# Windowed edge-aggregation block: row gathers, window scatter-adds and index preparation rescheduled across GpSimd and the Vector engine

A Trainium2 kernel in raw Bass, reviewed for correctness before it was run.

## The reference

~~~python
import numpy as np
import jax
import jax.numpy as jnp
def _softmax(x, axis=-1):
    return jax.nn.softmax(x, axis=axis)
def _gelu(x):
    return jax.nn.gelu(x, approximate=True)
def _silu(x):
    return jax.nn.silu(x)
def _sigmoid(x):
    return jax.nn.sigmoid(x)
def _layernorm(x, axis=-1, eps=1e-05):
    m = jnp.mean(x, axis=axis, keepdims=True)
    v = jnp.var(x, axis=axis, keepdims=True)
    return (x - m) / jnp.sqrt(v + eps)
def _scatter_add(tgt, idx, src, axis=0):
    return tgt.at[idx].add(src)
def _segment_sum(src, seg, n):
    return jax.ops.segment_sum(src, seg, n)
kernel_name = 'mk_gps_d1_gnn_r8_841c73'
def setup_inputs(seed: int=0):
    np.random.seed(seed)
    _w = jnp.asarray
    def _rec_inputs():
        import jax
        import jax.numpy as jnp
        _gk = jax.random.key(seed)
        x = -0.0006008 + 1.001 * jax.random.normal(jax.random.fold_in(_gk, 1), (6250, 256), jnp.float32)
        src = jax.random.randint(jax.random.fold_in(_gk, 2), (100000,), 0, 6250, jnp.int32)
        dst = jax.random.randint(jax.random.fold_in(_gk, 3), (100000,), 0, 6250, jnp.int32)
        _o = jnp.argsort(dst, stable=True)
        src = src[_o]
        dst = dst[_o]
        return (x, src, dst)
    x, src, dst = _rec_inputs()
    def _L0_gnn_setup():
        import jax, jax.numpy as jnp
        import numpy as np
        N_NODES = 1250
        N_EDGES = 40000
        D_IN = 256
        D_OUT = 256
        NEG_SLOPE = 0.2
        key = jax.random.key(seed)
        ks = jax.random.split(key, 8)
        feature = jax.random.normal(ks[0], (N_NODES, D_IN), dtype=jnp.float32)
        src = jax.random.randint(ks[1], (N_EDGES,), 0, N_NODES, dtype=jnp.int32)
        dst = jax.random.randint(ks[2], (N_EDGES,), 0, N_NODES, dtype=jnp.int32)
        s = 1.0 / np.sqrt(D_IN)
        W_s = jax.random.normal(ks[3], (D_OUT, D_IN), dtype=jnp.float32) * s
        W_t = jax.random.normal(ks[4], (D_OUT, D_IN), dtype=jnp.float32) * s
        W_attn = jax.random.normal(ks[5], (1, D_OUT), dtype=jnp.float32) * (1.0 / np.sqrt(D_OUT))
        W_fc = jax.random.normal(ks[6], (D_OUT, D_IN), dtype=jnp.float32) * s
        b_fc = jnp.zeros((D_OUT,), dtype=jnp.float32)
        return {'feature': feature, 'src': src, 'dst': dst, 'W_s': W_s, 'W_t': W_t, 'W_attn': W_attn, 'W_fc': W_fc, 'b_fc': b_fc}
    _L0_gnn_all = _L0_gnn_setup()
    _L0_gnn_in = {k: v for k, v in _L0_gnn_all.items() if k in ('W_s', 'W_t', 'W_attn', 'W_fc', 'b_fc')}
    del _L0_gnn_all
    def _L0_mix_setup():
        import jax, jax.numpy as jnp
        import numpy as np
        HEADS, DIM_HEAD = (8, 64)
        EPS = 1e-05
        def instance_norm(t):
            mu = jnp.mean(t, axis=-1, keepdims=True)
            var = jnp.mean((t - mu) ** 2, axis=-1, keepdims=True)
            return (t - mu) * jax.lax.rsqrt(var + EPS)
        key = jax.random.key(seed)
        k1, k2, k3, k4 = jax.random.split(key, 4)
        B, N, D = (8, 1024, 256)
        inner = HEADS * DIM_HEAD
        x = jax.random.normal(k1, (B, N, D), jnp.float32)
        w_qkv = jax.random.normal(k2, (3 * inner, D), jnp.float32) / np.sqrt(D).astype(np.float32)
        w_out = jax.random.normal(k3, (D, inner), jnp.float32) / np.sqrt(inner).astype(np.float32)
        b_out = 0.01 * jax.random.normal(k4, (D,), jnp.float32)
        return {'x': x, 'w_qkv': w_qkv, 'w_out': w_out, 'b_out': b_out}
    _L0_mix_all = _L0_mix_setup()
    _L0_mix_in = {k: v for k, v in _L0_mix_all.items() if k in ('w_qkv', 'w_out', 'b_out')}
    del _L0_mix_all
    def _L0_ffn_setup():
        import math
        import jax, jax.numpy as jnp
        import numpy as np
        CAPACITY_FACTOR = 1.25
        key = jax.random.key(seed)
        ks = jax.random.split(key, 5)
        B, L, D, F, E = (8, 1024, 256, 1024, 8)
        h = jax.random.normal(ks[0], (B, L, D), dtype=jnp.float32)
        gate_w = jax.random.normal(ks[1], (D, E), dtype=jnp.float32) * 0.02
        gate_b = jnp.zeros((E,), dtype=jnp.float32)
        w1 = jax.random.normal(ks[2], (E, D, F), dtype=jnp.float32) * (1.0 / math.sqrt(D))
        b1 = jnp.zeros((E, F), dtype=jnp.float32)
        w2 = jax.random.normal(ks[3], (E, F, D), dtype=jnp.float32) * (1.0 / math.sqrt(F))
        b2 = jnp.zeros((E, D), dtype=jnp.float32)
        return {'h': h, 'gate_w': gate_w, 'gate_b': gate_b, 'w1': w1, 'b1': b1, 'w2': w2, 'b2': b2}
    _L0_ffn_all = _L0_ffn_setup()
    _L0_ffn_in = {k: v for k, v in _L0_ffn_all.items() if k in ('gate_w', 'gate_b', 'w1', 'b1', 'w2', 'b2')}
    del _L0_ffn_all
    return {'x': x, 'src': src, 'dst': dst, 'L0_gnn_W_s': _L0_gnn_in['W_s'], 'L0_gnn_W_t': _L0_gnn_in['W_t'], 'L0_gnn_W_attn': _L0_gnn_in['W_attn'], 'L0_gnn_W_fc': _L0_gnn_in['W_fc'], 'L0_gnn_b_fc': _L0_gnn_in['b_fc'], 'L0_mix_w_qkv': _L0_mix_in['w_qkv'], 'L0_mix_w_out': _L0_mix_in['w_out'], 'L0_mix_b_out': _L0_mix_in['b_out'], 'L0_ffn_gate_w': _L0_ffn_in['gate_w'], 'L0_ffn_gate_b': _L0_ffn_in['gate_b'], 'L0_ffn_w1': _L0_ffn_in['w1'], 'L0_ffn_b1': _L0_ffn_in['b1'], 'L0_ffn_w2': _L0_ffn_in['w2'], 'L0_ffn_b2': _L0_ffn_in['b2']}
def reference(x, src, dst, L0_gnn_W_s, L0_gnn_W_t, L0_gnn_W_attn, L0_gnn_W_fc, L0_gnn_b_fc, L0_mix_w_qkv, L0_mix_w_out, L0_mix_b_out, L0_ffn_gate_w, L0_ffn_gate_b, L0_ffn_w1, L0_ffn_b1, L0_ffn_w2, L0_ffn_b2):
    import jax
    import jax.numpy as jnp
    def _L0_gnn_ref(feature, src, dst, W_s, W_t, W_attn, W_fc, b_fc):
        import jax, jax.numpy as jnp
        import numpy as np
        N_NODES = 1250
        N_EDGES = 40000
        D_IN = 256
        D_OUT = 256
        NEG_SLOPE = 0.2
        n = feature.shape[0]
        proj_s = feature @ W_s.T
        proj_t = feature @ W_t.T
        z = proj_s[src] + proj_t[dst]
        z = jnp.where(z >= 0, z, NEG_SLOPE * z)
        e = (z @ W_attn.T)[:, 0]
        m = jax.ops.segment_max(e, src, num_segments=n)
        m = jnp.where(jnp.isfinite(m), m, 0.0)
        e_exp = jnp.exp(e - m[src])
        denom = jax.ops.segment_sum(e_exp, src, num_segments=n)
        alpha = e_exp / denom[src]
        msg = feature[src] * alpha[:, None]
        agg = jax.ops.segment_sum(msg, dst, num_segments=n)
        return agg @ W_fc.T + b_fc
    def _L0_mix_ref(x, w_qkv, w_out, b_out):
        import jax, jax.numpy as jnp
        import numpy as np
        HEADS, DIM_HEAD = (8, 64)
        EPS = 1e-05
        def instance_norm(t):
            mu = jnp.mean(t, axis=-1, keepdims=True)
            var = jnp.mean((t - mu) ** 2, axis=-1, keepdims=True)
            return (t - mu) * jax.lax.rsqrt(var + EPS)
        B, N, _ = x.shape
        H, Dh = (HEADS, DIM_HEAD)
        qkv = jnp.einsum('bnd,ed->bne', x, w_qkv)
        q, k, v = jnp.split(qkv, 3, axis=-1)
        def to_heads(t):
            return t.reshape(B, N, H, Dh).transpose(0, 2, 1, 3)
        q, k, v = (to_heads(q), to_heads(k), to_heads(v))
        k = instance_norm(k)
        v = instance_norm(v)
        dots = jnp.einsum('bhnd,bhne->bhde', k, v)
        out = jnp.einsum('bhnd,bhde->bhne', q, dots) / N
        out = out.transpose(0, 2, 1, 3).reshape(B, N, H * Dh)
        return jnp.einsum('bne,de->bnd', out, w_out) + b_out
    def _L0_ffn_ref(h, gate_w, gate_b, w1, b1, w2, b2):
        import math
        import jax, jax.numpy as jnp
        import numpy as np
        CAPACITY_FACTOR = 1.25
        B, L, D = h.shape
        E = gate_w.shape[1]
        T = B * L
        C = max(1, math.ceil(CAPACITY_FACTOR * T / E))
        x = h.reshape(T, D)
        logits = x @ gate_w + gate_b
        probs = jax.nn.softmax(logits, axis=-1)
        idx = jnp.argmax(probs, axis=-1)
        prb = jnp.take_along_axis(probs, idx[:, None], axis=1)[:, 0]
        one_hot = jax.nn.one_hot(idx, E, dtype=jnp.float32)
        pos = (jnp.cumsum(one_hot, axis=0) * one_hot).sum(-1).astype(jnp.int32) - 1
        kept = pos < C
        pos_safe = jnp.where(kept, pos, C)
        buf = jnp.zeros((E, C, D), dtype=h.dtype).at[idx, pos_safe].set(x, mode='drop')
        hmid = jax.nn.relu(jnp.einsum('ecd,edf->ecf', buf, w1) + b1[:, None, :])
        ybuf = jnp.einsum('ecf,efd->ecd', hmid, w2) + b2[:, None, :]
        pos_g = jnp.minimum(pos, C - 1)
        y_tok = ybuf[idx, pos_g] * (prb * kept)[:, None]
        y = y_tok.reshape(B, L, D)
        y = jnp.nan_to_num(y, nan=0.0, posinf=10000.0, neginf=-10000.0)
        return y
    xn = _layernorm(x, axis=-1)
    x = x + _L0_gnn_ref(xn, src, dst, L0_gnn_W_s, L0_gnn_W_t, L0_gnn_W_attn, L0_gnn_W_fc, L0_gnn_b_fc) + _L0_mix_ref(xn[None], L0_mix_w_qkv, L0_mix_w_out, L0_mix_b_out)[0]
    x = x + _L0_ffn_ref(_layernorm(x, axis=-1)[None], L0_ffn_gate_w, L0_ffn_gate_b, L0_ffn_w1, L0_ffn_b1, L0_ffn_w2, L0_ffn_b2)[0]
    return x
_drawn_inputs = setup_inputs
def setup_inputs(seed=0):
    import zlib
    import numpy as np
    out = dict(_drawn_inputs(seed))
    spreads = {'L0_gnn_b_fc': (0.0, 0.1),
     'L0_ffn_gate_b': (0.0, 0.1),
     'L0_ffn_b1': (0.0, 0.723),
     'L0_ffn_b2': (0.0, 0.51)}
    factors = {'L0_mix_b_out': 4.961}
    for name, (base, spread) in spreads.items():
        noise = np.random.default_rng([zlib.crc32(name.encode()), seed]).standard_normal(out[name].shape)
        drawn = base * np.exp(spread * noise) if base else spread * noise
        out[name] = jnp.asarray(drawn.astype(out[name].dtype))
    for name, factor in factors.items():
        out[name] = (out[name] * factor).astype(out[name].dtype)
    return out
~~~

## The kernel before

This version passed the check below.

Parts that the change does not touch are left out, as marked.

~~~python
import concourse.bass as bass
from concourse import mybir
from contextlib import ExitStack
F32 = mybir.dt.float32
I32 = mybir.dt.int32
ALU = mybir.AluOpType
ACT = mybir.ActivationFunctionType
AX = mybir.AxisListType
P = 128
FLOAT_MAX = 3.4028234663852886e38
BIG = 1.0e30
LN_EPS = 1e-5
SLOPE = 0.2
class Steps:
    def __init__(self, eng, sem):
        self.eng, self.sem, self.base, self.n = eng, sem, 0, 0
    def enter(self, i, first, per_pass):
        self.start, self.per_pass = self.base + self.n, per_pass
        self.base, self.n = self.start + (i - first) * per_pass, 0
    def leave(self, passes):
        assert self.n == self.per_pass, (self.n, self.per_pass)
        self.base, self.n = self.start + passes * self.per_pass, 0
# ... lines 23 to 25 left out
    def wait(self, but=0):
        self.eng.wait_ge(self.sem, self.base + self.n - but)
    def hold(self, past):
        hold(self.eng, self.sem, self.base + self.n, past)
    def then(self, ins):
# ... lines 31 to 38 left out
RSQRT_STEPS = 10
def wait(eng, sem, value):
    if not isinstance(value, int) or value > 0:
        eng.wait_ge(sem, value)
def hold(eng, sem, value, held):
    if not isinstance(value, int) or value > 0:
        eng.wait_ge(sem, value)
        eng.sem_inc(held, 1)
def at(v, t):
    if isinstance(t, int):
        return v[:, t, :]
    return v[:, bass.ds(t, 1), :].rearrange("p a c -> p (a c)")
def span(t, n):
    return slice(t, t + n) if isinstance(t, int) else bass.ds(t, n)
def graph_transformer_kernel(nc, x, src, dst, W_s, W_t, W_attn, W_fc, b_fc, w_qkv, w_out, b_out,
                             gate_w, gate_b, w1, b1, w2, b2, out):
    N, D = x.shape
    E = src.shape[0]
    NT = (N + P - 1) // P
    NP = NT * P
    TAIL = N - (NT - 1) * P
    PAD_NODE = NP - 1
    HALF = 8
    PASS = 2 * HALF
    PASSES = (E + P * PASS - 1) // (P * PASS)
    ET = PASSES * PASS
    HALVES = 2 * PASSES
    EC = ET + PASS
    FULL_B = E // (P * P)
    FULL_T = E // P - FULL_B * P
    REST = E % P
    ZW = D + 2
    HEADS, DH = 8, 64
    INNER = HEADS * DH
    PAIRS = INNER // P
    NE, _, F = w1.shape
    FT = F // P
    CAP = max(1, -(-5 * N // (4 * NE)))
    CT = (CAP + P - 1) // P
    SLOTS = CT * P
    DC = D // P
    TABW = 3 * NT
    ROWW = D + 2
    ACCS = 4
    ACC_ROWS = NP + P
    assert DC == 2 and NT == PASSES
    proj_s = nc.dram_tensor("proj_s", (NP, ZW), F32, kind="Internal").ap()
    proj_t = nc.dram_tensor("proj_t", (NP, ZW), F32, kind="Internal").ap()
    node_rows = nc.dram_tensor("node_rows", (NP, ROWW), F32, kind="Internal").ap()
    edge_rows = nc.dram_tensor("edge_rows", (2, ET * P), F32, kind="Internal").ap()
    acc = [nc.dram_tensor(f"acc{a}", (ACC_ROWS, D), F32, kind="Internal").ap() for a in range(ACCS)]
    moe_in = nc.dram_tensor("moe_in", (NE * SLOTS + NP, D), F32, kind="Internal").ap()
    moe_out = nc.dram_tensor("moe_out", (NE * SLOTS, D), F32, kind="Internal").ap()
    with ExitStack() as ctx:
        def sb(name, shape, dt=F32):
            return ctx.enter_context(nc.sbuf_tensor(name, shape, dt))
        def sem(name):
            return ctx.enter_context(nc.semaphore(name))
        s_held = sem("held")
        psum = ctx.enter_context(nc.psum_tensor("psum", [P, 8, 512], F32))
# ... lines 99 to 184 left out
        LOADS = 12
# ... lines 186 to 189 left out
        FIRST = len(jobs)
# ... lines 191 to 196 left out
        GROUPS = len(jobs) // 4
        dve = Steps(nc.vector, s_dve)
        with nc.Block() as block:
# ... lines 200 to 252 left out
            def _(v):
# ... lines 254 to 329 left out
                dve.then(v.tensor_tensor(misfit[0:HALVES, :], extremes[0:HALVES, 1:2], extremes[0:HALVES, 0:1], ALU.subtract))
                v.tensor_scalar(misfit[0:HALVES, :], misfit[0:HALVES, :], P - 0.5, None, ALU.is_gt).then_inc(s_ends, 1)
                v.tensor_scalar(diagonal[0:HALVES, :], ident[0:HALVES, 0:HALVES], extremes[0:HALVES, 0:1], None, ALU.mult).then_inc(s_ends, 1)
                v.wait_ge(s_base, 1)
                dve.done(v.memset(win_rows[:, HALVES:], 0))
# ... lines 335 to 351 left out
            def _(pe):
# ... lines 353 to 405 left out
                for c in range(DC):
                    pe.matmul(psum[:, 3, HALVES + 1 + c:HALVES + 2 + c], attn[0:1, c * P:(c + 1) * P], ones[0:1, 0:1], start=True, stop=True)
                pe.matmul(psum[:, 3, HALVES:HALVES + 1], ones[0:HALVES, :], misfit[0:HALVES, :], start=True, stop=True).then_inc(s_base, 1)
            @block.scalar
            def _(act):
# ... lines 411 to 494 left out
        Z_BANK = (0, 1, 2, 7)
        APART = 2.0 ** 100
# ... lines 497 to 503 left out
        with nc.Block() as block:
            @block.gpsimd
            def _(g):
# ... lines 507 to 521 left out
                with g.Else():
                    def half(i, h):
                        k = 2 * i + h
                        hold(g, s_idx, k + 1, s_held)
                        LAG = HALF // 2
                        def first(u):
                            g.indirect_dma_start(z[:, HALF * h + u, :], None, proj_s, bass.IndirectOffsetOnAxis(
                                ap=idx[h][:, 0, u:u + 1], axis=0)).then_inc(s_zin1[u % LAG], 16)
                        def second(u):
                            hold(g, s_zin1[u % LAG], 16 * (2 * k + u // LAG + 1), s_held)
                            g.indirect_dma_start(z[:, HALF * h + u, :], None, proj_t, bass.IndirectOffsetOnAxis(
                                ap=idx[h][:, 1, u:u + 1], axis=0), compute_op=ALU.add).then_inc(s_zin[HALF * h + u], 16)
                        for u in range(LAG):
                            first(u)
# ... lines 536 to 544 left out
            def _(act):
                with act.If(windowed(act) > 0):
                    def fetch_sources(k):
                        hold(act, s_pen, HALF * k, s_held)
                        act.dma_start(src_row, edge_rows[0, span(k * HALF * P, HALF * P)].partition_broadcast(P)).then_inc(s_srcr, 16)
                    def penalties(i, h):
                        k = 2 * i + h
# ... lines 552 to 598 left out
                with act.Else():
                    def leaky(i, h, u):
                        T = PASS * i + HALF * h + u
# ... lines 602 to 633 left out
            def _(pe):
# ... lines 635 to 677 left out
                with pe.Else():
                    for b in range(4):
                        pe.matmul(psum[:, 4 + b, 0:2 * TABW], zeros[:, 0:P], zeros[:, 0:2 * TABW], start=True, stop=True).then_inc(s_tab, 1)
                    def half(i, h):
                        k = 2 * i + h
                        for u in range(HALF):
                            T = HALF * k + u
# ... lines 685 to 707 left out
            def _(v):
                with v.If(windowed(v) > 0):
                    dve = Steps(v, s_path2)
                    def indices(k, h):
                        dve.done(v.tensor_copy(w_win[h], win_rows[:, span(k, 1)]))
                        v.tensor_copy(w_idx[h], edges[:, 0, span(HALF * k, HALF)]).then_inc(s_idx, 1)
                    def sources(k, h):
                        v.tensor_scalar(neg_src[h], attr[:, 0, span(HALF * k, HALF)], -APART, None, ALU.mult).then_inc(s_neg, 1)
                    def hot(k):
                        wait(v, s_dstr, 16 * k + 16)
                        v.tensor_scalar(hot_T, dst_row, win_base[:, span(k, 1)], row_id[:, :], ALU.subtract, ALU.is_equal).then_inc(s_hotT, 1)
                    def table(c):
                        return psum[:, 5:7, 0:8 * NT].rearrange("p b (t c) -> p b t c", c=2 * NT)[:, :, :, c * NT:(c + 1) * NT]
# ... lines 721 to 753 left out
                    PER_MERGE = 7
                    def step(i, h, first=False, last=False, ending=False):
                        k = 2 * i + h
                        def next_score(u):
                            if not last:
                                weighted_sum(k + 1, 1 - h, u)
                        if not last:
                            hot(k + 1)
                        wait(v, s_tab, 2 * k - 2)
                        lo = attr[:, 2, span(HALF * k, HALF)].unsqueeze(2).to_broadcast([P, HALF, P])
                        hi = attr[:, 1, span(HALF * k, HALF)].unsqueeze(2).to_broadcast([P, HALF, NT])
                        dve.done(v.tensor_tensor(lo_w[h], lo, count[:, :].unsqueeze(1).to_broadcast([P, HALF, P]), ALU.is_equal))
                        wait(v, s_vexp, HALF * k)
# ... lines 767 to 769 left out
                        for u in range(HALF):
                            if u % 4 == 0:
                                hold(v, s_row, 2 * k + u // 4 + 1, s_held)
                            v.tensor_tensor_reduce(ttr_w[:, u, :], psum[:, 3 + u // 4, (u % 4) * P:(u % 4 + 1) * P], pen_w[:, u, :], 1.0, -3.0e38,
                                                   ALU.subtract, ALU.max, top_w[:, u:u + 1]).then_inc(s_top, 1)
                        dve.done(v.tensor_copy(score_all[:, span(HALF * k, HALF)], score_w[h]))
                        wait(v, s_top, HALF * k + HALF)
                        v.tensor_tensor(expo_w, score_w[h], top_w, ALU.subtract).then_inc(s_dif, 1)
                        dve.done(v.tensor_tensor(top_share, top_w, inv_count, ALU.mult))
                        if not ending:
                            wait(v, s_in[1 - h], 16 * (HALF + 1) * (i + 1 + h))
                            indices(k + 3, 1 - h)
                            sources(k + 2, h)
                        dve.wait()
# ... lines 784 to 787 left out
                        else:
                            merge(k - 1, next_score)
                        if not last:
                            wait(v, s_sc, HALF * k + 2 * HALF)
                        dve.wait()
                        wait(v, s_hot, k + 1)
                    PER_STEP = 3 + 1 + 1 + 1 + PER_MERGE
                    dve.then(v.tensor_scalar(attn_w, attn[:, :], 1.0 - SLOPE, None, ALU.mult))
                    indices(0, 0)
                    indices(1, 1)
                    sources(0, 0)
                    sources(1, 1)
                    hot(0)
                    wait(v, s_in[0], 16 * (HALF + 1))
                    indices(2, 0)
                    for u in range(HALF):
                        weighted_sum(0, 0, u)
# ... lines 805 to 813 left out
                    step(PASSES - 1, 1, last=True, ending=True)
                    merge(HALVES - 1, lambda u: None)
                    dve.wait()
                with v.Else():
                    dve = Steps(v, s_path2)
                    def prepare(i, h):
                        c = span(PASS * i + HALF * h, HALF)
                        dve.done(v.tensor_copy(at3[h], attr[:, :, c]))
                        v.tensor_copy(idx[h], edges[:, :, c]).then_inc(s_idx, 1)
                    def merge(k):
                        wait(v, s_ev, 4 * k + 4)
# ... lines 825 to 843 left out
                    MERGE = 12
                    def half(i, h):
                        k = 2 * i + h
                        for u in range(HALF):
                            T = HALF * k + u
# ... lines 849 to 858 left out
                        for u in range(HALF):
                            T = HALF * k + u
# ... lines 861 to 863 left out
                            dve.done(v.tensor_scalar(pen[:, u % 2, :], row[:, 0:P], at3[h][:, 0, u:u + 1], -BIG, ALU.not_equal, ALU.mult))
                            dve.hold(s_held)
                            v.tensor_tensor_reduce(ttr_out[:, u % 2, 0:P], row[:, P:2 * P], pen[:, u % 2, :], 1.0, -3.0e38, ALU.add, ALU.max,
                                                   top[:, u:u + 1]).then_inc(s_top, 1)
# ... lines 868 to 870 left out
                        dve.done(v.tensor_tensor(hi_hot[h][:, :, 0:NT], hot, top.unsqueeze(2).to_broadcast([P, HALF, NT]), ALU.mult))
                        dve.then(v.tensor_copy(score_all[:, span(HALF * k, HALF)], score[h]))
                        wait(v, s_exp, k + 1)
                        v.tensor_tensor(hi_hot[h][:, :, 2 * NT:3 * NT], hot, expo.unsqueeze(2).to_broadcast([P, HALF, NT]),
# ... lines 875 to 877 left out
                    PER = 2 * (MERGE + 2 + HALF + 2 + 1)
# ... lines 879 to 895 left out
            def _(sp):
# ... lines 897 to 899 left out
                with sp.If(windowed(sp) > 0):
                    def fetch(k):
                        sp.dma_start(dst_row, edge_rows[1, span(k * HALF * P, HALF * P)].partition_broadcast(P)).then_inc(s_dstr, 16)
                    fetch(0)
                    clear(acc[0][NT * P:ACC_ROWS, :])
                    clear(acc[1][(NT - 1) * P:ACC_ROWS, :])
                    clear(moe_in[NT * P:NE * SLOTS, :])
                    with sp.Fori(0, NT) as k:
                        hold(sp, s_hotT, k + 1, s_held)
                        fetch(k + 1)
                        clear(acc[0][span(k * P, P), :])
                        clear(moe_in[span(k * P, P), :])
                    with sp.Fori(0, HALVES - 1 - NT) as k:
                        hold(sp, s_hotT, k + NT + 1, s_held)
                        fetch(k + NT + 1)
                        clear(acc[1][span(k * P, P), :])
                    sp.wait_ge(s_zero, 16 * (3 + 2 * NT + HALVES - 1 - NT))
                with sp.Else():
                    for a in range(ACCS):
# ... lines 919 to 921 left out
        m = Arena()
        idx = [m.take(HALF).bitcast(I32) for _ in range(2)]
        dst_h = [m.take(HALF) for _ in range(2)]
        score_h = [m.take(HALF) for _ in range(2)]
        out_idx = [m.take(HALF).bitcast(I32) for _ in range(2)]
        rows = m.take(PASS, ROWW)
        msg = m.take(HALF, D)
        weight = m.take(2, 1)
# ... lines 930 to 932 left out
        earlier = m.take(HALF)
        away = m.take(HALF)
        x_tile = m.take(D)
        squares = m.take(2, INNER)
        k_sb = m.take(INNER)
        v_sb = m.take(INNER)
        var = m.take(2, HEADS)
        norm_kv = m.take(HEADS)
        inv_kv = m.take(HEADS)
        scratch = m.take(HEADS)
        trash = m.take(1)
        to_window = [m.take(1).bitcast(I32) for _ in range(2)]
        rel = [m.take(HALF) for _ in range(2)]
        wide_diff = m.take(HALF)
        wide_alpha = m.take(HALF)
        wide_picked = m.take(HALF, P)
        window = m.take(2, D)
        s_idx, s_mr = sem("row_indices_ready"), sem("max_rsum_stored")
        s_rows = [sem(f"rows_in{i}") for i in range(PASS)]
        s_acc = [sem(f"accumulated{a}") for a in range(ACCS)]
        s_dr, s_oi, s_w3, s_pick, s_m, s_msg = sem("dst_rows_broadcast"), sem("out_indices_ready"), sem("weights_done"), sem("picks_done"), sem("messages_ready"), sem("messages_copied")
        s_xt3, s_kv, s_sq, s_kc, s_nv, s_dots = sem("mix_x_ready"), sem("kv_ready"), sem("squares_done"), sem("keys_copied"), sem("values_ready"), sem("dots_added")
        s_red = sem("squares_summed")
        s_half, s_wacc = s_rows[0:2], s_acc[0:2]
        s_to, s_diff, s_wexp, s_win = sem("to_window_ready"), sem("differences_ready"), sem("window_weights_done"), sem("window_sums_done")
        s_xz, s_xr = sem("x_padding_zero"), sem("x_loaded_again")
        s_path3 = sem("path_steps3")
        with nc.Block() as block:
            @block.sync
            def _(sp):
                sp.dma_start(node_rows.rearrange("(t p) c -> p t c", p=P)[:, :, D:ROWW], max_rsum[:, :, :]).then_inc(s_mr, 16)
                sp.wait_ge(s_xz, 1)
                sp.dma_start(x_all[:, 0:NT - 1, :], x[0:(NT - 1) * P, :].rearrange("(t p) c -> p t c", p=P)).then_inc(s_xr, 16)
                sp.dma_start(x_all[0:TAIL, NT - 1, :], x[(NT - 1) * P:N, :]).then_inc(s_xr, 16)
                sp.wait_ge(s_xr, 32)
            @block.gpsimd
            def _(g):
                g.wait_ge(s_mr, 16)
                with g.If(windowed(g) > 0):
                    def fetch_half(k, h):
                        hold(g, s_idx, k + 1, s_held)
                        for u in range(HALF):
                            g.indirect_dma_start(rows[:, HALF * h + u, :], None, node_rows,
                                                 bass.IndirectOffsetOnAxis(ap=idx[h][:, u:u + 1], axis=0)).then_inc(s_half[h], 16)
                    def add_window(i, h):
                        k = 2 * i + h
                        hold(g, s_to, k + 1, s_held)
                        hold(g, s_msg, k + 1, s_held)
                        hold(g, s_wacc[h], 16 * i, s_held)
                        g.indirect_dma_start(acc[h], bass.IndirectOffsetOnAxis(ap=to_window[h], axis=0), window[:, h, :],
                                             None, compute_op=ALU.add).then_inc(s_wacc[h], 16)
                    def step(i):
                        fetch_half(2 * i + 1, 1)
                        add_window(i, 0)
                        fetch_half(2 * i + 2, 0)
                        add_window(i, 1)
                    fetch_half(0, 0)
                    step(0)
                    with g.Fori(1, PASSES) as i:
                        step(i)
                    for h in range(2):
                        g.wait_ge(s_wacc[h], 16 * PASSES)
                    g.wait_ge(s_half[0], 16 * HALF * (PASSES + 1))
                with g.Else():
                    def gather(k, h):
                        hold(g, s_idx, k + 1, s_held)
                        return lambda u: g.indirect_dma_start(
                            rows[:, HALF * h + u, :], None, node_rows,
                            bass.IndirectOffsetOnAxis(ap=idx[h][:, u:u + 1], axis=0)).then_inc(s_rows[HALF * h + u], 16)
                    def scatter(k, h, u):
                        a = u % ACCS
                        n = (HALF // ACCS) * k + u // ACCS
                        hold(g, s_msg, HALF * k + u + 1, s_held)
                        hold(g, s_acc[a], 16 * n, s_held)
                        g.indirect_dma_start(acc[a], bass.IndirectOffsetOnAxis(ap=out_idx[h][:, u:u + 1], axis=0), msg[:, u, :],
                                             None, compute_op=ALU.add).then_inc(s_acc[a], 16)
                    def half(i, h):
                        k = 2 * i + h
                        fetch = gather(k + 1, 1 - h)
                        hold(g, s_oi, k + 1, s_held)
                        for u in range(HALF):
                            fetch(u)
                            scatter(k, h, u)
                    fetch = gather(0, 0)
                    for u in range(HALF):
                        fetch(u)
                    half(0, 0)
                    half(0, 1)
                    with g.Fori(1, PASSES) as i:
                        half(i, 0)
                        half(i, 1)
                    for a in range(ACCS):
                        g.wait_ge(s_acc[a], 16 * (ET // ACCS))
                    for u in range(HALF):
                        g.wait_ge(s_rows[u], 16 * (PASSES + 1))
            @block.scalar
            def _(act):
                def mix(i):
                    wait(act, s_kv, i)
                    act.copy(x_tile, at(xn_all, i)).then_inc(s_xt3, 1)
                    wait(act, s_kv, i + 1)
                    wait(act, s_red, i)
# ... lines 1035 to 1038 left out
                with act.If(windowed(act) > 0):
                    def step(i, h):
                        k = 2 * i + h
                        wait(act, s_diff, k + 1)
                        act.activation(wide_diff, wide_diff, ACT.Exp).then_inc(s_wexp, 1)
                        wait(act, s_win, HALF * k + HALF)
                        wait(act, s_wacc[h], 16 * i)
                        act.copy(window[:, h, :], psum[:, h, 0:D]).then_inc(s_msg, 1)
                    step(0, 0)
# ... lines 1048 to 1053 left out
                with act.Else():
                    def half(i, h):
                        k = 2 * i + h
                        for u in range(HALF):
                            T = HALF * k + u
                            wait(act, s_rows[HALF * h + u], 16 * (i + 1))
                            wait(act, s_pick, T - 1)
                            act.activation(weight[:, u % 2, :], rows[:, HALF * h + u, D:D + 1], ACT.Exp, scale=-1.0,
                                           bias=score_h[h][:, u:u + 1]).then_inc(s_w3, 1)
# ... lines 1063 to 1065 left out
                    def give(i, h, u):
                        k = 2 * i + h
                        T = HALF * k + u
# ... lines 1069 to 1079 left out
            def _(pe):
# ... lines 1081 to 1097 left out
                with pe.If(windowed(pe) > 0):
                    def window_sums(i, h):
                        k = 2 * i + h
                        wait(pe, s_msg, k - 1)
                        for u in range(HALF):
                            wait(pe, s_pick, HALF * k + u + 1)
                            pe.matmul(psum[:, h, 0:D], wide_picked[:, u, :], rows[:, HALF * h + u, 0:D],
                                      start=(u == 0), stop=(u == HALF - 1)).then_inc(s_win, 1)
                    def step(i, first=False):
                        window_sums(i, 0)
                        if not first:
                            add_dots(i - 1)
                        keys_values(i)
# ... lines 1111 to 1115 left out
                with pe.Else():
                    def spread(i, h):
                        k = 2 * i + h
                        wait(pe, s_idx, k + 1)
                        wait(pe, s_pick, HALF * k)
                        for u in range(HALF):
                            mm = pe.matmul(psum[:, u // 4, (u % 4) * P:(u % 4 + 1) * P], dst_h[h][:, u:u + 1].to_broadcast([P, P]), ident[:, :],
                                           start=True, stop=True)
                        mm.then_inc(s_dr, 1)
                    def sums(i, h):
                        k = 2 * i + h
                        for u in range(HALF):
                            T = HALF * k + u
                            wait(pe, s_pick, T + 1)
                            wait(pe, s_msg, T - 1)
                            pe.matmul(psum[:, 2 + u % 2, 0:D], picked[:, u % 2, :], rows[:, HALF * h + u, 0:D],
                                      start=True, stop=True).then_inc(s_m, 1)
                    def whole(i):
                        spread(i, 0)
                        sums(i, 0)
                        keys_values(i)
                        spread(i, 1)
                        sums(i, 1)
                        add_dots(i)
                    whole(0)
                    with pe.Fori(1, PASSES) as i:
                        whole(i)
            @block.vector
            def _(v):
                v.memset(x_all[96:P, NT - 1, :], 0.0).then_inc(s_xz, 1)
                def mix(i, dve):
                    wait(v, s_sq, 2 * i + 2)
                    dve.done(v.tensor_reduce(var[:, 0, :], squares[:, 0, :].rearrange("p (h d) -> p h d", d=DH), AX.X, ALU.add))
                    ins = v.tensor_reduce(var[:, 1, :], squares[:, 1, :].rearrange("p (h d) -> p h d", d=DH), AX.X, ALU.add)
                    ins.then_inc(s_red, 1)
                    wait(v, s_red, i + 1)
                    dve.wait()
                    dve.then(v.tensor_scalar(var, var, 1.0 / DH, LN_EPS, ALU.mult, ALU.add))
                    dve.then(v.tensor_tensor(norm_kv, var[:, 0, :], var[:, 1, :], ALU.mult))
                    rsqrt(v, dve, inv_kv, norm_kv, scratch)
                    wait(v, s_dots, i)
                    v.tensor_tensor(v_sb.rearrange("p (h d) -> p h d", d=DH), psum[:, 5, :].rearrange("p (h d) -> p h d", d=DH),
                                    inv_kv.unsqueeze(2).to_broadcast([P, HEADS, DH]), ALU.mult).then_inc(s_nv, 1)
                PER_MIX = 3 + RSQRT_STEPS
                with v.If(windowed(v) > 0):
                    dve = Steps(v, s_path3)
                    def prepare(i, h):
                        c = span(PASS * i + HALF * h, HALF)
                        dve.done(v.tensor_scalar(rel[h], dst_f[:, c], win_base[:, span(2 * i + h, 1)], None, ALU.subtract))
                        dve.done(v.tensor_copy(score_h[h], score_all[:, c]))
                        v.tensor_copy(idx[h], edges[:, 0, c]).then_inc(s_idx, 1)
                    def step(i, h):
                        k = 2 * i + h
                        wait(v, s_wacc[h], 16 * i)
                        v.tensor_copy(to_window[h], win_nodes[:, span(k, 1)]).then_inc(s_to, 1)
                        wait(v, s_half[h], 16 * HALF * (i + 1))
                        row = rows[:, HALF * h:HALF * h + HALF, :]
                        v.tensor_tensor(wide_diff, score_h[h], row[:, :, D], ALU.subtract).then_inc(s_diff, 1)
                        wait(v, s_wexp, k + 1)
                        dve.then(v.tensor_tensor(wide_alpha, wide_diff, row[:, :, D + 1], ALU.mult))
                        wait(v, s_win, HALF * k)
                        for u in range(HALF):
                            v.tensor_scalar(wide_picked[:, u, :], count[:, :], rel[h][:, u:u + 1], wide_alpha[:, u:u + 1],
                                            ALU.is_equal, ALU.mult).then_inc(s_pick, 1)
                        wait(v, s_win, HALF * k + HALF)
                        prepare(i + 1, h)
                    PER_STEP = 1 + 2
                    prepare(0, 0)
                    prepare(0, 1)
                    step(0, 0)
                    step(0, 1)
                    mix(0, dve)
                    with v.Fori(1, PASSES) as i:
                        dve.enter(i, 1, 2 * PER_STEP + PER_MIX)
                        step(i, 0)
                        step(i, 1)
                        mix(i, dve)
                    dve.leave(PASSES - 1)
                with v.Else():
                    dve = Steps(v, s_path3)
                    def prepare(i, h):
                        c = span(PASS * i + HALF * h, HALF)
                        dve.done(v.tensor_copy(dst_h[h], dst_f[:, c]))
                        dve.done(v.tensor_copy(score_h[h], score_all[:, c]))
                        v.tensor_copy(idx[h], edges[:, 0, c]).then_inc(s_idx, 1)
                    def half(i, h):
                        k = 2 * i + h
                        wait(v, s_dr, k + 1)
                        row = [psum[:, u // 4, (u % 4) * P:(u % 4 + 1) * P] for u in range(HALF)]
                        for u in range(HALF):
                            dve.wait(1)
                            dve.done(v.scalar_tensor_tensor(out=skip_out[:, u % 2, :], in0=row[u], scalar=dst_h[h][:, u:u + 1], in1=below[:, :],
                                                                  op0=ALU.is_equal, op1=ALU.mult, accum_out=earlier[:, u:u + 1]))
                        dve.wait()
                        dve.then(v.tensor_scalar(away, dst_h[h], trash, -1.0, ALU.subtract, ALU.mult))
                        dve.then(v.scalar_tensor_tensor(out=away, in0=earlier, scalar=1.0, in1=away, op0=ALU.min, op1=ALU.mult))
                        wait(v, s_acc[ACCS - 1], 16 * (HALF // ACCS) * (k - 1))
                        v.tensor_tensor(out_idx[h], away, dst_h[h], ALU.add).then_inc(s_oi, 1)
                        for u in range(HALF):
                            T = HALF * k + u
                            wait(v, s_w3, T + 1)
                            dve.then(v.tensor_tensor(alpha[:, u % 2, :], weight[:, u % 2, :], rows[:, HALF * h + u, D + 1:D + 2], ALU.mult))
                            wait(v, s_m, T - 1)
                            v.tensor_scalar(picked[:, u % 2, :], row[u], dst_h[h][:, u:u + 1], alpha[:, u % 2, :], ALU.is_equal,
                                            ALU.mult).then_inc(s_pick, 1)
                        wait(v, s_m, HALF * k + HALF)
                        wait(v, s_pick, HALF * k + HALF)
                        prepare(i + 1, h)
                    PER_HALF = HALF + 2 + HALF + 2
                    dve.then(v.tensor_scalar(trash, row_id[:, :], float(NP), None, ALU.add))
# ... lines 1226 to 1261 left out
        with nc.Block() as block:
            @block.sync
            def _(sp):
                def loads(n):
                    def load(t, slot):
                        wait(sp, s_sum, t - 1)
                        for a in range(n):
                            sp.dma_start(parts[:, slot, a, :], acc[a][span(t * P, P), :]).then_inc(s_pin[slot], 16)
                    load(0, 0)
                    load(1, 1)
# ... lines 1272 to 1390 left out
            def _(v):
# ... lines 1392 to 1406 left out
                def residual(t, slot):
# ... lines 1408 to 1411 left out
                    v.tensor_tensor(xt, xt, summed[:, slot, 0, :], ALU.add).then_inc(s_xa, 1)
                    hold(v, s_xa, t + 1, s_held)
                    dve.done(v.bn_stats(stats, xt))
                    dve.hold(s_held)
                    dve.then(v.bn_aggr(pair[:, slot, :], stats))
                    dve.done(v.tensor_copy(at(mean_var, t), pair[:, slot, :]))
# ... lines 1418 to 1522 left out
        HG = 2 * FT
        IG = DC * CT // 4
        with nc.Block() as block:
            @block.sync
            def _(sp):
                sp.dma_start(b2_all, b2.partition_broadcast(P)).then_inc(s_b2, 16)
                def load(e, s):
                    wait(sp, s_y, CT * (e - 1))
                    ei = span(e, 1)
                    sp.dma_start(w1_sb[:, s, :, :], w1[ei, :, :].rearrange("a (c p) f -> p (a c) f", p=P)).then_inc(s_win[s], 16)
                    sp.dma_start(w2_sb[:, s, :].rearrange("p (f d) -> p f d", d=D), w2[ei, :, :].rearrange("a (f p) d -> p (a f) d", p=P)).then_inc(s_win[s], 16)
                    sp.dma_start(rows_in[:, s, :].rearrange("p (t c) -> p t c", c=D),
                                 moe_in[span(e * SLOTS, SLOTS), :].rearrange("(t p) c -> p t c", p=P)).then_inc(s_win[s], 16)
                def store(e, s):
                    for j in range(CT):
                        wait(sp, s_yc, CT * e + j + 1)
                        sp.dma_start(moe_out[span(e * SLOTS + j * P, P), :], y_sb[:, j % 2, :]).then_inc(s_ys[j % 2], 16)
                load(0, 0)
                load(1, 1)
# ... lines 1542 to 1551 left out
            def _(pe):
                def expert_(e, s):
                    wait(pe, s_win[s], 48 * ((e - s) // 2 + 1) if isinstance(e, int) else 24 * (e - s) + 48)
                    for q in range(IG):
                        wait(pe, s_itc, IG * e + q - 1)
# ... lines 1557 to 1561 left out
                    for f in range(FT):
                        for n in range(2):
                            G = HG * e + 2 * f + n
# ... lines 1565 to 1583 left out
            def _(act):
                def expert_(e):
# ... lines 1586 to 1590 left out
                    for f in range(FT):
                        for n in range(2):
                            G = HG * e + 2 * f + n
# ... lines 1594 to 1596 left out
                            act.activation(hid[:, f, n * 512:(n + 1) * 512], psum[:, bank, :], ACT.Relu,
                                           bias=b1T[:, span(e * FT + f, 1)]).then_inc(s_hc, 1)
                expert_(0)
                with act.Fori(1, NE) as i:
# ... lines 1601 to 1612 left out
        RING = 7
# ... lines 1614 to 1622 left out
        with nc.Block() as block:
# ... lines 1624 to 1630 left out
            def _(v):
                def tile(i, u):
# ... lines 1633 to 1635 left out
                    yu = y[:, u, :]
                    v.tensor_scalar(yu, got[:, u, :], gate_prob[:, span(t, 1)], None, ALU.mult).then_inc(s_rd, 1)
                    wait(v, s_rd, t + 1)
                    dve.done(v.tensor_scalar(high, yu, FLOAT_MAX, None, ALU.is_gt))
# ... lines 1640 to 1654 left out
            def _(sp):
                def store(t, u):
                    wait(sp, s_o, t + 1)
                    sp.dma_start(out[span(t * P, P), :], y[:, u, :]).then_inc(s_os[u], 16)
                with sp.Fori(0, NT // RING - 1) as i:
                    for u in range(RING):
# ... lines 1661 to 1667 left out
_INS = ['x', 'src', 'dst', 'L0_gnn_W_s', 'L0_gnn_W_t', 'L0_gnn_W_attn', 'L0_gnn_W_fc', 'L0_gnn_b_fc', 'L0_mix_w_qkv',
        'L0_mix_w_out', 'L0_mix_b_out', 'L0_ffn_gate_w', 'L0_ffn_gate_b', 'L0_ffn_w1', 'L0_ffn_b1', 'L0_ffn_w2',
        'L0_ffn_b2']
def kernel(**inputs):
# ... lines 1672 to 1677 left out
    for name in _INS:
        a = _np.ascontiguousarray(inputs[name])
        arrays[f"in_{name}_dram"] = a
        args.append(nc.dram_tensor(f"in_{name}_dram", a.shape, _mybir.dt.from_np(a.dtype), kind="ExternalInput").ap())
    args.append(nc.dram_tensor("out_0_dram", tuple(inputs['x'].shape), _mybir.dt.float32, kind="ExternalOutput").ap())
# ... lines 1683 to 1686 left out
~~~

## The change

In the windowed branch of the third phase, the gather for half k+2 should start as early as possible instead of waiting for all window sums of half k. The edge indices are published as soon as the previous gather into the same half has landed. Each row slot is then released singly by the matmul that consumed it, through `s_win`. The accumulating store of a finished window is issued in the middle of the next gather into that half, so that GpSimd keeps issuing gathers while the Scalar engine evacuates the window.

~~~diff
--- before.py
+++ after.py
@@ -971,26 +971,26 @@
                 with g.If(windowed(g) > 0):
                     def fetch_half(k, h):
                         hold(g, s_idx, k + 1, s_held)
                         for u in range(HALF):
+                            hold(g, s_win, HALF * (k - 2) + u + 1, s_held)
                             g.indirect_dma_start(rows[:, HALF * h + u, :], None, node_rows,
                                                  bass.IndirectOffsetOnAxis(ap=idx[h][:, u:u + 1], axis=0)).then_inc(s_half[h], 16)
-                    def add_window(i, h):
-                        k = 2 * i + h
+                            if u == HALF // 2 - 1 and not (isinstance(k, int) and k < 2):
+                                add_window(k - 2, h)
+                    def add_window(k, h):
                         hold(g, s_to, k + 1, s_held)
                         hold(g, s_msg, k + 1, s_held)
-                        hold(g, s_wacc[h], 16 * i, s_held)
+                        hold(g, s_wacc[h], 8 * (k - h), s_held)
                         g.indirect_dma_start(acc[h], bass.IndirectOffsetOnAxis(ap=to_window[h], axis=0), window[:, h, :],
                                              None, compute_op=ALU.add).then_inc(s_wacc[h], 16)
-                    def step(i):
+                    fetch_half(0, 0)
+                    fetch_half(1, 1)
+                    fetch_half(2, 0)
+                    with g.Fori(1, PASSES) as i:
                         fetch_half(2 * i + 1, 1)
-                        add_window(i, 0)
                         fetch_half(2 * i + 2, 0)
-                        add_window(i, 1)
-                    fetch_half(0, 0)
-                    step(0)
-                    with g.Fori(1, PASSES) as i:
-                        step(i)
+                    add_window(HALVES - 1, 1)
                     for h in range(2):
                         g.wait_ge(s_wacc[h], 16 * PASSES)
                     g.wait_ge(s_half[0], 16 * HALF * (PASSES + 1))
                 with g.Else():
@@ -1162,25 +1162,30 @@
                     def prepare(i, h):
                         c = span(PASS * i + HALF * h, HALF)
                         dve.done(v.tensor_scalar(rel[h], dst_f[:, c], win_base[:, span(2 * i + h, 1)], None, ALU.subtract))
                         dve.done(v.tensor_copy(score_h[h], score_all[:, c]))
-                        v.tensor_copy(idx[h], edges[:, 0, c]).then_inc(s_idx, 1)
+                    def indices(i, h):
+                        v.tensor_copy(idx[h], edges[:, 0, span(PASS * i + HALF * h, HALF)]).then_inc(s_idx, 1)
                     def step(i, h):
                         k = 2 * i + h
                         wait(v, s_wacc[h], 16 * i)
                         v.tensor_copy(to_window[h], win_nodes[:, span(k, 1)]).then_inc(s_to, 1)
                         wait(v, s_half[h], 16 * HALF * (i + 1))
+                        indices(i + 1, h)
+                        dve.wait()
                         row = rows[:, HALF * h:HALF * h + HALF, :]
                         v.tensor_tensor(wide_diff, score_h[h], row[:, :, D], ALU.subtract).then_inc(s_diff, 1)
                         wait(v, s_wexp, k + 1)
                         dve.then(v.tensor_tensor(wide_alpha, wide_diff, row[:, :, D + 1], ALU.mult))
                         wait(v, s_win, HALF * k)
                         for u in range(HALF):
                             v.tensor_scalar(wide_picked[:, u, :], count[:, :], rel[h][:, u:u + 1], wide_alpha[:, u:u + 1],
                                             ALU.is_equal, ALU.mult).then_inc(s_pick, 1)
-                        wait(v, s_win, HALF * k + HALF)
+                        wait(v, s_pick, HALF * k + HALF)
                         prepare(i + 1, h)
                     PER_STEP = 1 + 2
+                    indices(0, 0)
+                    indices(0, 1)
                     prepare(0, 0)
                     prepare(0, 1)
                     step(0, 0)
                     step(0, 1)
~~~

## The check

The check is the build for the chip, then a run in the instruction-level simulator with its race detector on. The run must end, and the outputs must be finite and agree with the reference within bounds. The ways it can end:

A. it passes
B. a data race: two accesses to the same memory (SBUF, PSUM or DRAM) that nothing orders, a PSUM bank conflict among them
C. a semaphore race: a wait that different increments can meet, or an increment or clear that is not ordered with a wait and can change what the wait sees
D. deadlock or hang: instructions wait on each other for ever, whether the build finds the cycle, the simulator stops, or the run times out
E. NaN or inf turns up in an output or on the way
F. wrong values: finite, but they differ from the reference by more than the check allows
G. a read of memory that was never written or still holds another tile's data, or an access out of bounds
H. the build refuses the kernel: no space, an operand or instruction that the hardware rules do not allow, or a check of the builder such as low-precision accumulation
I. the chip stops the program with an error

## The review, before the run

E = 100000 and N = 6250 give PASSES = 49 and HALVES = 98. Destinations are sorted at about 16 edges per node, so 1024 edges span about 64 nodes. The edited windowed branch should therefore be the one that runs.

**Row slots (`rows`).** This carries the most risk, because `s_idx` no longer implies that the old rows were consumed. The guard is now `hold(g, s_win, HALF * (k - 2) + u + 1, s_held)`.
- PE increments `s_win` once per matmul in order, so that value means matmul u of half k-2 has finished reading slot `HALF * h + u`.
- For k = 0 the values are -15 to -8 and for k = 1 they are -7 to 0, so no wait is emitted. For k = 2 they are 1 to 8.
- The Vector engine also reads columns D and D+1 of all eight slots. `wide_diff` is ordered by `s_diff` and `s_wexp`. `wide_alpha` is under `dve.then`, before the first pick. Picks feed `s_pick`, PE, then `s_win`, so the chain covers both reads.

**Index buffers (`idx`).** `indices(i + 1, h)` follows `wait(v, s_half[h], 16 * HALF * (i + 1))`, so all eight gathers reading `idx[h]` are complete. The next gather into that half needs this very `s_idx` increment. `s_half[h]` therefore cannot run past the waited total, and partial DMA counts cannot satisfy it. The numbering holds: two initial calls, then step k publishes count k+3, which `hold(g, s_idx, k + 1, …)` expects for half k+2.

**`rel`, `score_h`, `wide_alpha`.**
- `prepare(i + 1, h)` now follows `wait(v, s_pick, HALF * k + HALF)`. The picks are the last readers of `rel[h]` and `wide_alpha`; `wide_diff` finished with `score_h[h]` earlier.
- The read of a new `score_h` is ordered by the added `dve.wait()`.
- Dve increments per step are still one `then` plus two `done`, so `PER_STEP = 1 + 2` matches the check in `leave`.

**`wide_picked`.** `wait(v, s_win, HALF * k)` before the picks is kept, so PE has finished with half k-1.

**Window stores.**
- `fetch_half(2, 0)` issues window 0. Each trip issues windows 2i-1 and 2i, reaching 96 at i = 48. The explicit `add_window(HALVES - 1, 1)` issues 97. That is 49 per parity, which matches `16 * PASSES`.
- `8 * (k - h)` equals 16 times the pass of that window, so accumulates on one `acc[h]` stay serial.
- On the first trip window 1 gives a register value of 0. That wait is trivially met, and no increment has been issued yet.
- `to_window[h]` and `window[:, h, :]` are still rewritten only after `s_wacc[h]` reaches `16 * i`.

**Deadlock.** The GpSimd order becomes G0, G1, first half of G2, A0, rest of G2, first half of G3, A1, and so on. Window k needs `s_msg` k+1, which needs all eight matmuls of half k. Those need gather k, already issued, and nothing from the rest of gather k+2. Vector step k+2 needs window k and gather k+2, as before. The Vector engine's wait at the end of a step is weaker than it was. The last gather, half 98, needs `s_idx` 99 and `s_win` at most 776, and 784 arrive.

**PSUM.** The Vector engine can now enter `mix` while PE still sums half (i, 1). That sum is in bank 1 and the Vector read is in bank 5. PE cannot rewrite bank 5 for the next pass, because `window_sums(i + 1, 0)` comes first and needs picks issued after `mix`. This closes the bank collision that the Trainium skill's PSUM page describes.

**Indices and build.** `edges` has EC = ET + PASS columns, so the extra `indices(PASSES, h)` is in bounds. `add_window` is defined before the first call of `fetch_half`. The count of symbolic waits per trip resembles that of the other branch. Numerics and per-accumulator order are unchanged.

The place that deserves the least trust is the per-slot release of `rows` through `s_win`, followed by the register wait whose value is 0 at i = 1.

Chances: A 89%, B 4%, C 2%, D 2%, E 0.5%, F 1%, G 0.5%, H 1%, I 0%.

Forecast: A

## The result

The version passed the check.

## An earlier try

An earlier version of this change failed with a data race:

~~~text
RaceCondition: Single-core race (core 0)
READ(pool_mem) without proper synchronization with prior op WRITE(pool_mem) which is DVE instruction #5077, but this READ is only synchronized with DVE instructions through #5074.
Prior Instruction I-5338 : DVE TensorCopy out=[dt.float32@pool_mem_set+32:[[13800, 128], [1, 8]]] in=[dt.float32@score_all_set:[[800, 128], [1, 8]]]  update:S[path_steps3]++1
Current Instruction I-5344 : DVE TensorTensor out=[dt.float32@pool_mem_set+9135:[[13800, 128], [1, 8]]] in=[dt.float32@pool_mem_set+32:[[13800, 128], [1, 8]], dt.float32@pool_mem_set+320:[[13800, 128], [258, 8]]] op=AluOpType.subtract  update:S[differences_ready]++1
~~~

From that version to this one:

~~~diff
--- before.py
+++ after.py
@@ -1165,18 +1165,19 @@
                         dve.done(v.tensor_copy(score_h[h], score_all[:, c]))
                     def indices(i, h):
                         v.tensor_copy(idx[h], edges[:, 0, span(PASS * i + HALF * h, HALF)]).then_inc(s_idx, 1)
                     def step(i, h):
                         k = 2 * i + h
                         wait(v, s_wacc[h], 16 * i)
                         v.tensor_copy(to_window[h], win_nodes[:, span(k, 1)]).then_inc(s_to, 1)
                         wait(v, s_half[h], 16 * HALF * (i + 1))
                         indices(i + 1, h)
+                        dve.wait()
                         row = rows[:, HALF * h:HALF * h + HALF, :]
                         v.tensor_tensor(wide_diff, score_h[h], row[:, :, D], ALU.subtract).then_inc(s_diff, 1)
                         wait(v, s_wexp, k + 1)
                         dve.then(v.tensor_tensor(wide_alpha, wide_diff, row[:, :, D + 1], ALU.mult))
                         wait(v, s_win, HALF * k)
                         for u in range(HALF):
                             v.tensor_scalar(wide_picked[:, u, :], count[:, :], rel[h][:, u:u + 1], wide_alpha[:, u:u + 1],
                                             ALU.is_equal, ALU.mult).then_inc(s_pick, 1)
                         wait(v, s_pick, HALF * k + HALF)
~~~

## Which parts matter

Each of these was run through the same check:

- the change without its part at lines 1172 to 1172 (from `row = rows[:, HALF * h:HALF * h + HALF, :]`) of the kernel before: failed with a data race ("RaceCondition: Single-core race (core 0) / READ(pool_mem) without proper synchronization with prior op WRITE(pool_mem) which is DVE instruction #5077, but this READ is only synchronized with DVE instructions through #5074. / Prior Instruction I-5338 : DVE TensorCopy out=[dt.float32@pool_mem_set+32:[[13800, 128], [1, 8]]] in=[dt.float32@score_all_set:[[800, 128], [1, 8]]]  update:S[path_steps3]++1")
- the change without its part at lines 1180 to 1183 (from `wait(v, s_win, HALF * k + HALF)`) of the kernel before: deadlocked ("DeadlockException: Deadlock detected! / simulate(): machine quiescent with 60 timeline(s) still parked — deadlock: /   core 0 I-3891: parked on SemWait { wait: SyncWait { sync_type: semaphore, id: 167, ant_name: Some("row_indices_ready"), wait_mode: sem_ge_imm, wait_value: Some(1), wait_reg: None }, receive_overhead_ns: 8 }")

## Why

The check passed. Two runs with a part left out, one of them repeating the earlier try's race, decide two of the risky places. The rest is reading.

**`score_h` before `wide_diff`.** In the kernel before, `prepare` ended with the copy into `idx[h]` that raises `s_idx`. The gather waited for that increment and the Vector engine waited for the gather. `wait(v, s_half[h], 16 * HALF * (i + 1))` thus also covered the earlier copy into `score_h[h]`. The change publishes indices before `prepare`, so that cover is gone, and `dve.wait()` after `indices(i + 1, h)` replaces it.

The race text fits this.
- By the `m.take` calls, `score_h[0]` starts at column 32 and `rows` at 64, so column 320 is `rows[:, 0, D]`.
- The copy's source starts at column 0 of `score_all`, as in `prepare(0, 0)`.
- If each call emits one instruction, I-5338 is that copy. Then come the two writes of `prepare(0, 1)`, the `to_window` copy, the `s_half` wait and the index copy. I-5344 is `wide_diff` of `step(0, 0)`.
- Counted the same way, with consecutive DVE numbers, #5077 is the score copy and #5074 is `indices(0, 0)`. That is the increment the first gather waits for.

Leaving out the part at line 1172, where the diff adds both `indices(i + 1, h)` and `dve.wait()`, gave the same race. The earlier try differs from this version by `dve.wait()` alone, so that line decides.

**The first indices.** `indices(0, 0)` and `indices(0, 1)` now stand before `prepare(0, 0)`. The run without the part at lines 1180 to 1183 deadlocked on `row_indices_ready` at 1.
- In code order, the Vector engine in that run reaches `wait(v, s_half[h], 16 * HALF * (i + 1))` in `step(0, 0)` first. Its first `indices` call stands after that wait.
- GpSimd's first act in the branch is `hold(g, s_idx, k + 1, s_held)` with k = 0, ahead of any gather.
- GpSimd waits for an increment behind the Vector wait, and the Vector wait needs GpSimd's gathers.

That part also holds the move from `s_win` to `s_pick` and removes both first calls together. The run does not test those edits singly.

**Row slots.** `s_idx` no longer implies that old rows were consumed. `hold(g, s_win, HALF * (k - 2) + u + 1, s_held)` does: PE increments `s_win` once per matmul, and that count means matmul u of half k-2 has ended. The Vector reads of columns D and D+1 finish before the picks that let that matmul start. Without the hold, a gather could overwrite rows that PE still reads. Without the `+ 1`, the slot could be released while its own matmul runs (both not run).

**Gather counts.** All eight gathers of a half share `s_half[h]`. The next gather into that half needs the `s_idx` increment issued after the full total was reached, so a later transfer cannot fill the count early.

**Window stores.** With 49 passes, `fetch_half(2, 0)` issues window 0 and the trips issue 1 to 96. `add_window(HALVES - 1, 1)` issues 97. That is 49 per accumulator, matching `16 * PASSES`. `8 * (k - h)` keeps the accumulating stores on each accumulator serial. Window k-2 needs no gather after gather k-2, which is already issued. A call for window k in the middle of gather k would wait on slots not yet requested (not run).

**What stays open.** No run removes the `s_win` hold, changes the window counts, or isolates the `s_pick` wait. The bodies of `done` and `then`, and parts of the PE and Scalar loops, are left out above. The failing runs do show that the check's inputs take the windowed branch, since the code shown uses `wide_diff` only there.

## On a chip

The pass leaves open whether the new schedule is faster on a chip; nothing shown times it. The Trainium skill's page on VectorE perf modes reports stale same-engine reads on trn2 without a semaphore, and also that one intervening Vector op removed them, so whether the earlier try's `score_h` read would really have been stale is not shown.

## The review in hindsight

The forecast was right. The step that decided it is "The read of a new `score_h` is ordered by the added `dve.wait()`": the earlier try and the run without that part both race exactly there. The count "two initial calls, then step k publishes count k+3" closes the other place a run tested, the deadlock on `row_indices_ready`.

The review gave its least trust to the per-slot release through `s_win` and the register wait of 0. No run tests either of them. The `score_h` line got one sentence, and the review did not say why the line is needed: the old order ran through the index copy at the end of `prepare`, which the change moved ahead of it. Comparing the old and new position of the `s_idx` increment shows this without a run.

One claim was left uncounted: "The count of symbolic waits per trip resembles that of the other branch" was asserted, not worked out. It did no harm here.

## What to carry to other kernels

When a change moves a semaphore increment earlier, list every write that used to precede it and was covered by it through a round trip over another engine. Check that some other wait still orders each such write before its reader, even when writer and reader share one in-order engine; here the score copy lost its cover and the detector reported the race. When a producer's step is moved behind a wait, check that the first trip still has a seed: without the early index copies this loop never started.
